# A change to a kernel

A Trainium2 kernel in raw Bass. Each change is traced through the code before it is run; then its result is given, and at the end why.

## The inputs

From the reference program:

~~~python
kernel_name = 'mk_adj_ffn_d2_adj_r2_8d6247'
~~~

The reference program's inputs, by name, type and shape:

~~~text
x: float32 [2048, 128]
adj: float32 [2048, 2048]
L0_gnn_w: float32 [128, 128]
L0_ffn_gate_w: float32 [128, 16]
L0_ffn_gate_b: float32 [16]
L0_ffn_w1: float32 [16, 128, 256]
L0_ffn_b1: float32 [16, 256]
L0_ffn_w2: float32 [16, 256, 128]
L0_ffn_b2: float32 [16, 128]
L0_ffn_gamma: float32 [128]
L0_ffn_beta: float32 [128]
L1_gnn_W_proj: float32 [128, 128]
L1_gnn_b_proj: float32 [128]
L1_gnn_W_gcn: float32 [128, 128]
L1_gnn_b_gcn: float32 [128]
L1_ffn_gate_w: float32 [128, 16]
L1_ffn_gate_b: float32 [16]
L1_ffn_w1: float32 [16, 128, 256]
L1_ffn_w2: float32 [16, 128, 256]
L1_ffn_w3: float32 [16, 256, 128]
~~~

## The kernel

This version passes the check below. Parts that the changes do not touch are left out, as marked.

~~~python
import concourse.bass as bass
from concourse import mybir
from contextlib import ExitStack
class Count:
    def __init__(self, engine, sem):
        self.engine, self.sem, self.n = engine, sem, 0
    def inc(self, instruction):
        instruction.then_inc(self.sem, 1)
        self.n += 1
    def wait(self):
        self.engine.wait_ge(self.sem, self.n)
def gnn_moe_gnn_moe_kernel(
    nc: bass.Bass,
    x: bass.AP,
    adj: bass.AP,
    L0_gnn_w: bass.AP,
    L0_ffn_gate_w: bass.AP,
    L0_ffn_gate_b: bass.AP,
    L0_ffn_w1: bass.AP,
    L0_ffn_b1: bass.AP,
    L0_ffn_w2: bass.AP,
    L0_ffn_b2: bass.AP,
# ... lines 23 to 34 left out
):
    f32, bf16 = mybir.dt.float32, mybir.dt.bfloat16
    i32, u32 = mybir.dt.int32, mybir.dt.uint32
    ALU = mybir.AluOpType
    ACT = mybir.ActivationFunctionType
    ENG = mybir.EngineType
    AX = mybir.AxisListType.X
    P = 128
    N, D = x.shape
    E, _, F = L0_ffn_w1.shape
    NT = N // P
    GT = 4
    NG = NT // GT
    GW = GT * P
    UNITS = [(0, 4), (4, 4), (8, 4), (12, 2), (14, 2)]
    NU = len(UNITS)
    MIXED = [(0, 2), (2, 2), (4, 4), (8, 4), (12, 4)]
    NM = len(MIXED)
    K = 2
    TOP = 350
    EPS = 1e-5
    C = K * GT
    RUN = N + P
    SLOTS = (K * N + E * (P - 1)) // P
    MAIN = K * N // P + E // 2 + 2
    RING = 4
    FH = F // P
    ROW = D + 2
    NOBODY = float(2 ** 20)
    LEAD = 8
    UP, DOWN = 2, 4
    FILTER_FROM, FILTER_TO = DOWN, MAIN
    WIDE_UNITS, CHUNKS = 3, 3 * NT
    EARLY = CHUNKS - (FILTER_TO - FILTER_FROM)
    ctx = ExitStack()
    with ctx:
        def sb(name, shape, dt=f32):
            return ctx.enter_context(nc.sbuf_tensor(name, shape, dt))
        def sem(name):
            return ctx.enter_context(nc.semaphore(name))
# ... lines 75 to 79 left out
        xres = sb("xres", [P, NT, D])
        xagg = sb("xagg", [P, NT, D])
# ... lines 82 to 88 left out
        ident = sb("ident", [P, P])
# ... lines 90 to 108 left out
        b1T = sb("b1T", [P, FH, E])
        deg = sb("deg", [P, NT])
        dis = sb("dis", [P, NT])
# ... lines 112 to 116 left out
        neg_half = sb("neg_half", [P, GT])
# ... lines 118 to 120 left out
        rstd = sb("rstd", [P, NT])
        shift = sb("shift", [P, NT])
# ... lines 123 to 155 left out
        b1_rows = slot_flat[0:E, 0:F]
# ... lines 157 to 160 left out
        EC = E * C
        def per_unit(u):
            n = UNITS[u][1]
            c = K * n
            ec = E * c
            flat = scratch[:, 128:192].bitcast(bf16)[:, 0:ec]
            return (n, c, ec, scratch[:, 0:n * E].rearrange("p (t e) -> p t e", t=n),
                    scratch[:, 64:64 + 8 * n].rearrange("p (t n) -> p t n", t=n),
                    scratch[:, 96:96 + 8 * n].bitcast(u32).rearrange("p (t n) -> p t n", t=n),
                    flat, flat.rearrange("p (e k t) -> p e k t", e=E, k=K))
# ... lines 171 to 177 left out
        bank = [ctx.enter_context(nc.psum_tensor(f"bank{n}", [P, 512], f32)) for n in range(8)]
        dispatched = nc.dram_tensor("dispatched", (E * RUN, ROW), f32, kind="Internal").ap()
        expert_out = nc.dram_tensor("expert_out", (K * N, D), f32, kind="Internal").ap()
        def pair(name):
            return [sem(f"{name}{l}") for l in range(2)]
        x_in = sem("x_in")
        small_in = sem("small_in")
# ... lines 185 to 191 left out
        b1_turned = sem("b1_turned")
        b1_ready = sem("b1_ready")
        adj_turned = sem("adj_turned")
        adjT_dve = sem("adjT_dve")
        adjT_act = sem("adjT_act")
        deg_ready = sem("deg_ready")
# ... lines 198 to 267 left out
        SMALL_LOADS = 13
        block = ctx.enter_context(nc.Block())
        def dve_blocks(t):
            return 2 - t % 2
        def dve_evicted(t):
            return sum(dve_blocks(r) for r in range(t))
        def routing_bank(u):
            return bank[(0, 1, 2, 1, 3)[u]]
        def sum_bank(u):
            return bank[(0, 1, 2, 3, 0)[u]][:, 0:UNITS[u][1] * P]
        def load_runs(engine, kind, l, experts):
            engine.wait_ge(consts, 1)
            engine.wait_ge(runs_known[l], 1)
            _, run_ends = nc.values_load_multi_w_load_instructions(
                run_end[0:1, experts[0]:experts[-1] + 1], engines=[kind], min_val=0, max_val=E * RUN - P,
                skip_runtime_bounds_check_because="an expert has at most N tokens of its run's N + P rows")
            for run_at in run_ends:
                engine.dma_start(dispatched[bass.ds(run_at, P), :], fill_rows[:]).then_inc(filled[l], 16)
        def piece(k):
            j, c = divmod(k, WIDE_UNITS)
            return adjT[:, j, c * GW:(c + 1) * GW]
        def late_piece(j):
            return adjT[:, j, WIDE_UNITS * GW:N]
        def window(table, kind, s, lo, hi, largest):
            _, values = nc.values_load_multi_w_load_instructions(
                table[0:1, bass.ds(s + (LEAD + lo), hi - lo)], engines=[kind], min_val=0, max_val=largest,
                skip_runtime_bounds_check_because="the vector engine clamps the tables' entries")
            return values
        def all_slots(table, kind, largest):
            half = MAIN // 2
            return window(table, kind, 0, 0, half, largest) + window(table, kind, half, 0, MAIN - half, largest)
        def run_slots(step, depth, held=None):
            for s in range(MAIN + depth):
                step(s, s, s, s // RING, s % RING, held)
        def live(lo, hi, back):
            return lo - back >= 0 and hi - back < MAIN
        def rounds(i, h, back):
            return i + (h - back) // RING, (h - back) % RING
        def is_beyond(engine):
            return engine.value_load(beyond[0:1, 0:1], min_val=0, max_val=1)
        def free_count(k, more):
            return k + 1 if len(more) == 1 else k + 1 + more[0]
        def beyond_main(engine, more, step):
            with engine.If(more[-1] > 0):
                with engine.Fori(MAIN, SLOTS) as s:
                    step(s, s - MAIN if len(more) == 1 else s - MAIN + more[0] * (SLOTS - MAIN))
        @block.sync
        def _(sp):
            more, exceeded = [], []
            for r in range(RING):
                sp.dma_start(nat[:, r, :], adj[r * P:(r + 1) * P, :]).then_inc(nat_in[r], 16)
                if r == 0:
                    sp.dma_start(xres[:], x.rearrange("(t p) d -> p t d", p=P)).then_inc(x_in, 16)
            with sp.Fori(1, NT // RING) as i:
                for r in range(RING):
                    sp.wait_ge(adj_turned, (i * RING + r - RING + 1) * GT)
                    sp.wait_ge(deg_ready, i * RING + r - RING + 1)
                    sp.wait_ge(nnz_ready, i * RING + r - RING + 1)
                    sp.dma_start(nat[:, r, :], adj[bass.ds((i * RING + r) * P, P), :]).then_inc(nat_in[r], 16)
# ... lines 327 to 335 left out
            ]:
                sp.dma_start(dst, src).then_inc(small_in, 16)
            sp.wait_ge(adj_turned, NT * GT)
            sp.wait_ge(deg_ready, NT)
            sp.wait_ge(nnz_ready, NT)
            sp.dma_start(w2_0, L0_ffn_w2.rearrange("e (h p) d -> p e h d", p=P)).then_inc(down_w_in[0], 16)
            def slots(l):
                load_runs(sp, ENG.SP, l, range(0, E // 2))
                def step(s, lo, hi, i, h, rows):
                    if live(lo, hi, 0):
                        if lo >= RING:
                            sp.wait_ge(row_turned[l], s - RING + 1)
                            sp.wait_ge(early_ready[l], s - RING + 1)
                        if isinstance(s, int) and s == 0:
                            sp.wait_ge(filled[l], 16 * E)
                            sp.wait_ge(scattered[l], 16 * K * NT)
                        sp.dma_start(slot_in[:, h, :],
                                     dispatched[bass.ds(rows[s], P), :]).then_inc(row_in[l][h], 16)
# ... lines 354 to 360 left out
                def one_more(s, k):
                    sp.wait_ge(x_free, free_count(k, more))
                    row, = window(slot_row, ENG.SP, s, 0, 1, E * RUN - P)
                    expert, = window(slot_expert, ENG.SP, s, 0, 1, E - 1)
                    sp.dma_start(slot_in[:, 0, :], dispatched[bass.ds(row, P), :]).then_inc(x_row_in, 16)
                    w = L0_ffn_w1.rearrange("e d f -> d e f") if l == 0 else w12_1.rearrange("p e w f -> p e (w f)")
                    sp.dma_start(up_w[l][:, 0:1, :], w[:, bass.ds(expert, 1), :]).then_inc(x_up_w_in, 16)
# ... lines 368 to 387 left out
            for g in range(NG):
                sp.wait_ge(combined[1], g + 1)
                sp.dma_start(out[g * GW:(g + 1) * GW, :].rearrange("(t p) d -> p t d", p=P),
                             xres[:, g * GT:(g + 1) * GT, :]).then_inc(stored, 16)
            sp.wait_ge(stored, 16 * NG)
        @block.gpsimd
        def _(pool):
            more = []
            G = nc.gpsimd
# ... lines 397 to 409 left out
            ]:
                steps.inc(ins)
            steps.wait()
            for ins in [
                G.affine_select(out=ident[:], in_=ident[:], compare_op=ALU.is_equal, fill=0.0,
# ... lines 415 to 425 left out
            ]:
                steps.inc(ins)
            steps.wait()
            G.memset(flag[:], 0).then_inc(consts, 1)
            def send_tokens(l):
                for u, (t0, n) in enumerate(UNITS):
                    pool.wait_ge(routed[l], u + 1)
                    for t in range(t0, t0 + n):
                        for k in range(K):
                            G.indirect_dma_start(
                                out=dispatched, out_offset=bass.IndirectOffsetOnAxis(ap=pos[:, k, t:t + 1], axis=0),
                                in_=xmoe[:, t, :], in_offset=None).then_inc(scattered[l], 16)
            last_row = pool.to_reg(K * N - 1)
            def return_rows(l):
                pool.wait_ge(slots_known[l], 1)
                def step(s, lo, hi, i, h, _):
                    if live(lo, hi, 0):
                        pool.wait_ge(early_ready[l], s + 1)
                        pool.wait_ge(out_ready[l], s + 1)
                        G.indirect_dma_start(
                            out=expert_out, out_offset=bass.IndirectOffsetOnAxis(ap=early[:, s:s + 1], axis=0),
                            in_=slot_out[:, h, :], in_offset=None, bounds_check=last_row,
                            oob_is_err=False).then_inc(row_out[l][h], 16)
                def carry(cell, signal):
                    G.tensor_tensor(carrier[:, cell:cell + 1], fill_rows[:, 0:1], fill_rows[:, 0:1],
                                    ALU.add).then_inc(signal, 1)
                def one_more(s, k):
                    pool.wait_ge(x_free, free_count(k, more))
                    pool.wait_ge(x_early, k + 1)
                    G.tensor_tensor(dest[:, 0:1], early[:, bass.ds(s, 1)], fill_rows[:, 0:1].bitcast(i32),
                                    ALU.add).then_inc(x_dest, 1)
                    pool.wait_ge(x_dest, k + 1)
                    pool.wait_ge(x_out_ready, k + 1)
                    carry(0, x_may_send)
                    G.indirect_dma_start(
                        out=expert_out, out_offset=bass.IndirectOffsetOnAxis(ap=dest[:, 0:1], axis=0),
                        in_=slot_out[:, 0, :], in_offset=None, bounds_check=last_row,
                        oob_is_err=False).then_inc(x_row_out, 16)
                    pool.wait_ge(x_may_send, k + 1)
                    pool.wait_ge(x_row_out, 16 * (k + 1))
                    carry(1, x_free)
                more.append(is_beyond(pool))
                run_slots(step, 0)
                with pool.If(more[-1] > 0):
                    for h in range(RING):
                        pool.wait_ge(row_out[l][h], 16 * len(range(h, MAIN, RING)))
                    carry(1, x_free)
                beyond_main(pool, more, one_more)
                with pool.If(more[-1] > 0):
                    done = SLOTS - MAIN
                    pool.wait_ge(x_free, free_count(done if l == 0 else more[0] * done + done, more))
                    carry(0, x_finished[l])
            def scale_and_shift(t0, n, signal):
                r, v = rstd[:, t0:t0 + n], shift[:, t0:t0 + n]
                steps.inc(G.tensor_scalar(v, mv[:, t0:t0 + n, 1], EPS, None, ALU.add))
                steps.wait()
                steps.inc(G.tensor_tensor(r, v, neg_half[:, 0:n], ALU.pow))
                steps.wait()
                steps.inc(G.tensor_tensor(v, mv[:, t0:t0 + n, 0], r, ALU.mult))
                steps.wait()
                G.tensor_scalar(v, v, -1.0, None, ALU.mult).then_inc(signal, 1)
            for g in range(NG):
                r, d, m = (a[:, g * GT:(g + 1) * GT] for a in (rstd, dis, shift))
                pool.wait_ge(input_stats_ready, g + 1)
                steps.inc(G.tensor_scalar(m, mv[:, g * GT:(g + 1) * GT, 1], EPS, None, ALU.add))
                steps.wait()
                steps.inc(G.tensor_tensor(r, m, neg_half[:], ALU.pow))
                pool.wait_ge(deg_ready, (g + 1) * GT)
                steps.inc(G.tensor_scalar(d, deg[:, g * GT:(g + 1) * GT], 1.0, None, ALU.add))
                steps.wait()
                steps.inc(G.tensor_tensor(d, d, neg_half[:], ALU.pow))
                steps.wait()
                steps.inc(G.tensor_tensor(r, r, d, ALU.mult))
                steps.wait()
                steps.inc(G.tensor_tensor(m, mv[:, g * GT:(g + 1) * GT, 0], r, ALU.mult))
                steps.wait()
                G.tensor_scalar(m, m, -1.0, None, ALU.mult).then_inc(xs_scale, 1)
                pool.wait_ge(xs_scale, g + 1)
                for t in range(g * GT, (g + 1) * GT):
                    last = G.tensor_scalar(xagg[:, t, :], xres[:, t, :], rstd[:, t:t + 1], shift[:, t:t + 1],
                                           ALU.mult, ALU.add)
                last.then_inc(xs_ready, 1)
            def unit_scales(l):
                for u in (0, 1):
                    pool.wait_ge(unit_stats, 2 * l + u + 1)
                    scale_and_shift(UNITS[u][0], UNITS[u][1], stats_ready[l])
            unit_scales(0)
            send_tokens(0)
            return_rows(0)
            pool.wait_ge(xn_ready[0], 3)
            pool.wait_ge(xn_small, 2)
            for t0, n in MIXED:
                xg = xres[:, t0:t0 + n, :]
                steps.inc(G.tensor_tensor(xg, xg, beta[:, :].unsqueeze(1).to_broadcast([P, n, D]), ALU.add))
            steps.wait()
            for m, (t0, n) in enumerate(MIXED):
                pool.wait_ge(mix_stats, m + 1)
                r, v = rstd[:, t0:t0 + n], shift[:, t0:t0 + n]
                steps.inc(G.tensor_scalar(v, mv[:, t0:t0 + n, 1], EPS, None, ALU.add))
                steps.wait()
                G.tensor_tensor(r, v, neg_half[:, 0:n], ALU.pow).then_inc(mix_scale, 1)
                pool.wait_ge(mix_scale, m + 1)
                pool.wait_ge(xn1_stats, m + 1)
                scale_and_shift(t0, n, xn1_scale)
            unit_scales(1)
            send_tokens(1)
            return_rows(1)
        @block.scalar
        def _(act):
            more = []
            for t in range(NT):
                act.wait_ge(nat_in[t % RING], (t // RING + 1) * 16)
                nc.scalar.activation(junkA, nat[:, t % RING, :], ACT.Copy,
                                     accum_out=deg[:, t:t + 1]).then_inc(deg_ready, 1)
                for q in range(dve_blocks(t), GT):
                    act.wait_ge(adj_turned, t * GT + q + 1)
                    nc.scalar.copy(adjT[:, q * GT:(q + 1) * GT, t * P:(t + 1) * P],
                                   bank[4 + q][:, :].rearrange("p (a b) -> p a b", a=GT)).then_inc(adjT_act, 1)
                act.wait_ge(deg_ready, t + 1)
            def aggregated_out(l, u):
                source, copy = sum_bank(u), wide[:, u % 2, 0:UNITS[u][1] * P]
                act.wait_ge(agg_done[l], u + 1)
                if u >= 2:
                    act.wait_ge(z_done[l], u - 1)
                if l == 0:
                    nc.scalar.copy(copy, source).then_inc(agg_out[l], 1)
                else:
                    nc.scalar.activation(copy, source, ACT.Relu, bias=gcn_b[:, 0:1]).then_inc(agg_out[l], 1)
            def elu_halves(u):
                t0, n = UNITS[u]
                act.wait_ge(z_done[0], u + 1)
                if u >= 1:
                    act.wait_ge(elu_used, 2 * u)
                z = bank[4 + u % 2]
                for t in range(n):
                    scale = dis[:, t0 + t:t0 + t + 1]
                    nc.scalar.activation(tmpA[:, t * P:(t + 1) * P], z[:, t * P:(t + 1) * P], ACT.Relu, scale=scale)
                    last = nc.scalar.activation(tmpB[:, t * P:(t + 1) * P], z[:, t * P:(t + 1) * P], ACT.Exp,
                                                scale=scale)
                last.then_inc(elu_parts, 1)
            def tokens_out(l, u):
                t0, n = UNITS[u]
                act.wait_ge(stats_ready[l], u + 1)
                for t in range(t0, t0 + n):
                    last = nc.scalar.activation(xmoe[:, t, 0:D], xres[:, t, :], ACT.Identity,
                                                bias=shift[:, t:t + 1], scale=rstd[:, t:t + 1])
                last.then_inc(xn_ready[l], 1)
            def xnT_out(l, u):
                n = UNITS[u][1]
                act.wait_ge(xn_turned[l], u + 1)
                if u >= 2:
                    act.wait_ge(logits_done[l], u - 1)
                nc.scalar.copy(xnT[u % 2][:, 0:n * P], bank[6 + u % 2][:, 0:n * P]).then_inc(xnT_ready[l], 1)
            def gap_exponent(l):
                act.wait_ge(gap_ready[l], NU)
                nc.scalar.activation(gap[:], gap[:], ACT.Exp).then_inc(gap_exp[l], 1)
                load_runs(act, ENG.Activation, l, range(E // 2, E))
            def filter_piece(k, a):
                act.wait_ge(squared, k + 1)
                nc.scalar.activation(a, a, ACT.Tanh).then_inc(filtered, 1)
# ... lines 586 to 604 left out
            def gatesT_out(g):
                act.wait_ge(gates_turned, g + 1)
                if g >= 2:
                    act.wait_ge(bias_done, g - 1)
                nc.scalar.copy(gatesT[g % 2], bank[4 + g % 2][0:E, :]).then_inc(gatesT_ready, 1)
            def up_weights(l, i, h, expert):
                w = L0_ffn_w1.rearrange("e d f -> d e f") if l == 0 else w12_1.rearrange("p e w f -> p e (w f)")
                act.dma_start(up_w[l][:, h:h + 1, :], w[:, bass.ds(expert, 1), :]).then_inc(up_w_in[l][h], 16)
            def first_up_weights(l):
                half = MAIN // 2
                held = window(slot_expert, ENG.Activation, 0, 0, half, E - 1)
                for s in range(UP):
                    up_weights(l, 0, s, held[s])
                return held + window(slot_expert, ENG.Activation, half, 0, MAIN - half, E - 1)
            def row_to_send(s, lo, i, h):
                ri, rh = rounds(i, h, DOWN)
                act.wait_ge(down_done[1], s - DOWN + 1)
                if lo - DOWN >= RING:
                    act.wait_ge(row_out[1][rh], 16 * ri)
                nc.scalar.copy(slot_out[:, rh, :], bank[6 + (h - DOWN) % 2][:, 0:D]).then_inc(out_ready[1], 1)
# ... lines 625 to 639 left out
            fl = act.value_load(flag[0:1, 0:1], min_val=0, max_val=N)
            act.wait_ge(b1_ready, 1)
            more.append(is_beyond(act))
            held = first_up_weights(0)
            run_slots(step0, DOWN, held)
            def one_more0(s, k):
                expert, = window(slot_expert, ENG.Activation, s, 0, 1, E - 1)
                act.wait_ge(x_up_done, k + 1)
                for f in range(FH):
                    last = nc.scalar.activation(hidT[:, 0, f * P:(f + 1) * P], bank[2][:, f * P:(f + 1) * P],
                                                ACT.Relu, bias=b1T[:, f, bass.ds(expert, 1)])
                last.then_inc(x_hidT_ready, 1)
# ... lines 652 to 664 left out
            def next_tokens(m):
                t0, n = MIXED[m]
                act.wait_ge(xn1_scale, m + 1)
                for t in range(t0, t0 + n):
                    last = nc.scalar.activation(xagg[:, t, :], xres[:, t, :], ACT.Identity,
                                                bias=shift[:, t:t + 1], scale=rstd[:, t:t + 1])
                last.then_inc(xn1_ready, 1)
            def next_turned(m):
                n = MIXED[m][1]
                act.wait_ge(xn1_turned, m + 1)
                nc.scalar.copy(wide[:, 0, 0:n * P], bank[4][:, 0:n * P]).then_inc(xn1T_ready, 1)
            def next_hidden(m):
                n = MIXED[m][1]
                act.wait_ge(proj_done, m + 1)
                nc.scalar.activation(wide[:, 1, 0:n * P], bank[5][:, 0:n * P], ACT.Tanh,
                                     bias=proj_b[:, 0:1]).then_inc(h2_ready, 1)
            def next_features(m):
                t0, n = MIXED[m]
                act.wait_ge(feat_done, m + 1)
                nc.scalar.copy(xagg[:, t0:t0 + n, :],
                               bank[6][:, 0:n * P].rearrange("p (a b) -> p a b", a=n)).then_inc(feat_ready, 1)
            def late_filter(first, end):
                for j in range(first, end):
                    filter_piece(CHUNKS + j, late_piece(j))
# ... lines 689 to 722 left out
            def step1(s, lo, hi, i, h, experts):
                if live(lo, hi, DOWN):
                    row_to_send(s, lo, i, h)
                if live(lo, hi, UP):
                    b = (h - UP) % 2
                    act.wait_ge(up_done[1], s - UP + 1)
                    if lo - UP >= 2:
                        act.wait_ge(hidT_ready[1], s - UP - 1)
                    nc.scalar.activation(silu[:, b, :], bank[2 + b][:, 0:F], ACT.Silu).then_inc(silu_ready, 1)
                if live(lo, hi, -UP):
                    up_weights(1, *rounds(i, h, -UP), experts[s + UP])
# ... lines 734 to 738 left out
            def one_more1(s, k):
                act.wait_ge(x_up_done, k + 1)
                nc.scalar.activation(silu[:, 0, :], bank[2][:, 0:F], ACT.Silu).then_inc(x_silu, 1)
                act.wait_ge(x_down_done, k + 1)
                nc.scalar.copy(slot_out[:, 0, :], bank[6][:, 0:D]).then_inc(x_out_ready, 1)
            beyond_main(act, more, one_more1)
        @block.vector
        def _(dve):
            more = []
            V = nc.vector
            steps = Count(dve, dve_step)
            def run(ins):
                steps.inc(ins)
                steps.wait()
            def rsqrt(y, v, add, n=GT):
                root_v, root_t = root_v4[:, 0:n], root_t4[:, 0:n]
                run(V.tensor_scalar(root_v, v, add, None, ALU.add))
                run(V.tensor_scalar(y.bitcast(i32), root_v.bitcast(i32), -0.5, float(0x5F3759DF),
                                    ALU.mult, ALU.add))
                for _ in range(3):
                    run(V.tensor_tensor(root_t, y, y, ALU.mult))
                    run(V.scalar_tensor_tensor(out=root_t, in0=root_t, scalar=-0.5, in1=root_v,
                                               op0=ALU.mult, op1=ALU.mult))
                    run(V.scalar_tensor_tensor(out=y, in0=root_t, scalar=1.5, in1=y,
                                               op0=ALU.add, op1=ALU.mult))
            signalled = {}
            def layer_stats(src, t0, signal=None, n=GT):
                for t in range(n):
                    steps.inc(V.bn_stats(stats[:, t, :], src[:, t0 + t, :]))
                steps.wait()
                for t in range(n):
                    last = V.bn_aggr(mv[:, t0 + t, :], stats[:, t, :])
                    if signal is None or t < n - 1:
                        steps.inc(last)
                    else:
                        last.then_inc(signal, 1)
                steps.wait()
                if signal is not None:
                    signalled[signal] = signalled.get(signal, 0) + 1
                    dve.wait_ge(signal, signalled[signal])
            for g in range(NG):
                for r in range(RING):
                    t = g * RING + r
                    dve.wait_ge(nat_in[r], (g + 1) * 16)
                    V.tensor_scalar(junkV, nat[:, r, :], 0.0, 0.0, ALU.is_gt, ALU.add,
                                    accum_out=nnz[:, t:t + 1]).then_inc(nnz_ready, 1)
                    for q in range(dve_blocks(t)):
                        dve.wait_ge(adj_turned, t * GT + q + 1)
                        V.tensor_copy(adjT[:, q * GT:(q + 1) * GT, t * P:(t + 1) * P],
                                      bank[4 + q][:, :].rearrange("p (a b) -> p a b", a=GT)).then_inc(adjT_dve, 1)
                    dve.wait_ge(nnz_ready, t + 1)
                    if t == 0:
                        dve.wait_ge(x_in, 16)
                        layer_stats(xres, 0, input_stats_ready)
                if g < NG - 1:
                    layer_stats(xres, (g + 1) * GT, input_stats_ready)
            run(V.tensor_scalar(over[:], nnz[:], float(TOP), None, ALU.is_gt))
            steps.inc(V.tensor_reduce(over_any[:], over[:], AX, ALU.max))
            dve.wait_ge(b1_turned, 1)
            V.tensor_copy(b1T[:, :, :], bank[4][:, 0:FH * E].rearrange("p (f e) -> p f e", f=FH)).then_inc(b1_ready, 1)
            def residual(l, u):
                t0, n = UNITS[u]
                xg = xres[:, t0:t0 + n, :]
                z = bank[4 + u % 2][:, 0:n * P].rearrange("p (t d) -> p t d", t=n)
                if l == 1:
                    dve.wait_ge(z_done[l], u + 1)
                    V.tensor_tensor(xg, z, xg, ALU.add).then_inc(z_used, 1)
                    dve.wait_ge(z_used, u + 1)
                    return
                relu, exp = tmpA[:, 0:n * P], tmpB[:, 0:n * P]
                dve.wait_ge(elu_parts, u + 1)
                V.scalar_tensor_tensor(out=relu, in0=exp, scalar=1.0, in1=relu, op0=ALU.min,
                                       op1=ALU.add).then_inc(elu_used, 1)
                dve.wait_ge(elu_used, 2 * u + 1)
                V.scalar_tensor_tensor(out=xg, in0=relu.rearrange("p (t d) -> p t d", t=n), scalar=-1.0, in1=xg,
                                       op0=ALU.add, op1=ALU.add).then_inc(elu_used, 1)
                dve.wait_ge(elu_used, 2 * u + 2)
            def statistics(l, u):
                t0, n = UNITS[u]
                if u < 2:
                    layer_stats(xres, t0, unit_stats, n)
                    return
                layer_stats(xres, t0, None, n)
                rsqrt(rstd[:, t0:t0 + n], mv[:, t0:t0 + n, 1], EPS, n)
                dve.wait_ge(stats_ready[l], u)
                V.scalar_tensor_tensor(out=shift[:, t0:t0 + n], in0=mv[:, t0:t0 + n, 0], scalar=-1.0,
                                       in1=rstd[:, t0:t0 + n], op0=ALU.mult,
                                       op1=ALU.mult).then_inc(stats_ready[l], 1)
            def small_tokens(l, u):
                t0, n = UNITS[u]
                dve.wait_ge(stats_ready[l], u + 1)
                for t in range(t0, t0 + n):
                    last = V.tensor_scalar(xmoe[:, t, 0:D], xres[:, t, :], rstd[:, t:t + 1], shift[:, t:t + 1],
                                           ALU.mult, ALU.add)
                last.then_inc(xn_small, 1)
            def gate_unit(l, u):
# ... lines 835 to 839 left out
                for t in range(n):
                    steps.inc(V.max(out=top[:, t, :], in_=logits[:, t, :]))
                steps.wait()
                for t in range(n):
                    steps.inc(V.max_index(out=topi[:, t, :], in_max=top[:, t, :], in_values=logits[:, t, :]))
                steps.wait()
                steps.inc(V.tensor_copy(chosen[:, :, t0:t0 + n], topi[:, :, 0:K].rearrange("p t k -> p k t")))
                steps.wait()
                for k in range(K):
                    V.tensor_tensor(onehot[:, :, k, :], iota_e[:, :].unsqueeze(2).to_broadcast([P, E, n]),
# ... lines 850 to 876 left out
            def plan_slots(l):
# ... lines 878 to 897 left out
                steps.inc(V.tensor_scalar(se_f[:], bank[5][:, 0:SLOTS], float(E - 1), None, ALU.min))
                steps.wait()
                V.tensor_scalar(slot_expert[0:1, LEAD:LEAD + SLOTS], bank[5][0:1, 0:SLOTS], float(E - 1), None,
                                ALU.min).then_inc(slots_known[l], 1)
            def token_weights(l):
                dve.wait_ge(gap_exp[l], 1)
                run(V.tensor_scalar(wsum[:], gap[:], 1.0, None, ALU.add))
                run(V.reciprocal(wk[:, 0, :], wsum[:]))
                run(V.tensor_tensor(wk[:, 1, :], wk[:, 0, :], gap[:], ALU.mult))
                steps.inc(V.tensor_tensor(swap[:, 0, :], chosen[:, 0, :], chosen[:, 1, :], ALU.is_gt))
                steps.inc(V.tensor_tensor(swap[:, 1, :], chosen[:, 0, :], chosen[:, 1, :], ALU.is_le))
                steps.wait()
                for k in range(K):
                    run(V.tensor_tensor(wsum[:], swap[:, 1 - k, :], wk[:, 0, :], ALU.mult))
                    run(V.tensor_tensor(wrow[:, k, :], swap[:, k, :], wk[:, 1, :], ALU.mult))
                    run(V.tensor_tensor(wrow[:, k, :], wrow[:, k, :], wsum[:], ALU.add))
            def square_piece(a):
                V.scalar_tensor_tensor(out=a, in0=a, scalar=0.0, in1=a, op0=ALU.max,
                                       op1=ALU.mult).then_inc(squared, 1)
            def combine(l, g, t0, n, acc):
                dve.wait_ge(tok_in[l][g], 16)
                for k in range(K):
# ... lines 920 to 927 left out
                    if k == 0:
                        steps.wait()
                steps.wait()
                dve.wait_ge(combined[l], g + 1)
            run(V.tensor_copy(base[:], base0[:]))
# ... lines 933 to 968 left out
            def bias_in(g):
                dve.wait_ge(bias_done, g + 1)
                steps.inc(V.tensor_tensor(xagg[:, g * GT:(g + 1) * GT, :],
                                          bank[g][:, :].rearrange("p (t d) -> p t d", t=GT),
                                          xmoe[:, g * GT:(g + 1) * GT, 0:D], ALU.add))
            def row_to_send(s, lo, i, h):
                ri, rh = rounds(i, h, DOWN)
                dve.wait_ge(down_done[0], s - DOWN + 1)
                if lo - DOWN >= RING:
                    dve.wait_ge(row_out[0][rh], 16 * ri)
                V.tensor_copy(slot_out[:, rh, :], bank[6 + (h - DOWN) % 2][:, 0:D]).then_inc(out_ready[0], 1)
            def row_arrived(l, s, lo, i, h):
                dve.wait_ge(row_turned[l], s + 1)
                V.tensor_copy(slotT[:, h % 2, :], bank[h % 2][:, 0:P]).then_inc(rowT_ready[l], 1)
                dve.wait_ge(row_in[l][h], 16 * (i + 1))
                V.scalar_tensor_tensor(out=early[:, bass.ds(s, 1)], in0=slot_in[:, h, D + 1:D + 2],
                                       scalar=se_f[:, bass.ds(s, 1)], in1=slot_in[:, h, D:D + 1],
                                       op0=ALU.is_equal, op1=ALU.add).then_inc(early_ready[l], 1)
            def step0(s, lo, hi, i, h, _):
                if live(lo, hi, DOWN):
                    row_to_send(s, lo, i, h)
                if live(lo, hi, 0):
                    row_arrived(0, s, lo, i, h)
                if lo >= FILTER_FROM and hi < FILTER_TO:
                    square_piece(piece(EARLY + s - FILTER_FROM))
            def row_beyond(l, s, k):
                dve.wait_ge(x_row_turned, k + 1)
                V.tensor_copy(slotT[:, 0, :], bank[0][:, 0:P]).then_inc(x_rowT_ready, 1)
                dve.wait_ge(x_row_in, 16 * (k + 1))
                V.scalar_tensor_tensor(out=early[:, bass.ds(s, 1)], in0=slot_in[:, 0, D + 1:D + 2],
                                       scalar=se_f[:, bass.ds(s, 1)], in1=slot_in[:, 0, D:D + 1],
                                       op0=ALU.is_equal, op1=ALU.add).then_inc(x_early, 1)
            def one_more0(s, k):
                row_beyond(0, s, k)
                dve.wait_ge(x_down_done, k + 1)
                V.tensor_copy(slot_out[:, 0, :], bank[6][:, 0:D]).then_inc(x_out_ready, 1)
# ... lines 1005 to 1016 left out
                    def chained(ins):
                        ins.then_inc(exact_step, 1)
                        k[0] += 1
                        dve.wait_ge(exact_step, r * per + k[0])
                        V.memset(over[:, 1:2], 0.0)
# ... lines 1022 to 1048 left out
            for g in range(NG - 1):
                bias_in(g)
            steps.wait()
            for m, (t0, n) in enumerate(MIXED):
                if m == 1:
# ... lines 1054 to 1056 left out
                for t in range(t0, t0 + n):
                    steps.inc(V.scalar_tensor_tensor(out=xagg[:, t, :], in0=xagg[:, t, :], scalar=mv[:, t, 0:1],
                                                     in1=gamma[:], op0=ALU.subtract, op1=ALU.mult))
                steps.wait()
                dve.wait_ge(mix_scale, m + 1)
                for t in range(t0, t0 + n):
                    steps.inc(V.scalar_tensor_tensor(out=xres[:, t, :], in0=xagg[:, t, :], scalar=rstd[:, t:t + 1],
                                                     in1=xres[:, t, :], op0=ALU.mult, op1=ALU.add))
                steps.wait()
                layer_stats(xres, t0, xn1_stats, n)
            dve.wait_ge(xn1_scale, NM)
# ... lines 1068 to 1096 left out
            def step1(s, lo, hi, i, h, _):
                if live(lo, hi, UP):
                    b = (h - UP) % 2
                    dve.wait_ge(silu_ready, s - UP + 1)
                    if lo - UP >= 2:
                        dve.wait_ge(down_done[1], s - UP - 1)
                    V.tensor_tensor(hidT[:, b, :], silu[:, b, :], bank[2 + b][:, F:2 * F],
                                    ALU.mult).then_inc(hidT_ready[1], 1)
                if live(lo, hi, 0):
                    row_arrived(1, s, lo, i, h)
            def one_more1(s, k):
                row_beyond(1, s, k)
                dve.wait_ge(x_silu, s - (MAIN - 1))
                V.tensor_tensor(hidT[:, 0, :], silu[:, 0, :], bank[2][:, F:2 * F],
                                ALU.mult).then_inc(x_hidT_ready, 1)
# ... lines 1112 to 1118 left out
        def _(pe):
            more = []
            T = nc.tensor
            pe.wait_ge(consts, 1)
            def products(g, tiles, first, last):
                return [lambda j=j: T.matmul(bank[g][:], xagg[:, j, :], adjT[:, j, g * GW:(g + 1) * GW],
                                             start=(j == first), stop=(j == last)) for j in tiles]
            def adj_rows(g, beside):
                for r in range(RING):
                    t = g * RING + r
                    pe.wait_ge(nat_in[r], (g + 1) * 16)
                    for q in range(GT):
                        if t >= 1:
                            mine = dve_blocks(t - 1)
                            if q < mine:
                                pe.wait_ge(adjT_dve, dve_evicted(t - 1) + q + 1)
                            else:
                                pe.wait_ge(adjT_act, GT * (t - 1) - dve_evicted(t - 1) + q - mine + 1)
                        for b in range(GT):
                            last = T.transpose(bank[4 + q][:, b * P:(b + 1) * P],
                                               nat[:, r, (q * GT + b) * P:(q * GT + b + 1) * P], ident[:])
                        last.then_inc(adj_turned, 1)
                        at = r * GT + q
                        if at == GT and beside:
                            all_in(g - 1)
                        if at >= GT:
                            steps = GT * (RING - 1)
                            for go in beside[(at - GT) * len(beside) // steps:(at - GT + 1) * len(beside) // steps]:
                                go()
            def all_in(g):
                rows = (g + 1) * RING
                pe.wait_ge(adjT_dve, dve_evicted(rows))
                pe.wait_ge(adjT_act, GT * rows - dve_evicted(rows))
                pe.wait_ge(xs_ready, g + 1)
            beside = []
            for g in range(NG):
                adj_rows(g, beside)
                beside = [go for i in range(min(g + 1, 2))
                          for go in products(i, range(0 if i == g else g * GT, (g + 1) * GT), 0, NT)]
            all_in(NG - 1)
            def to_token_major(l, u):
                n = UNITS[u][1]
                pe.wait_ge(agg_out[l], u + 1)
                if u >= 2 and l == 0:
                    pe.wait_ge(elu_parts, u - 1)
                if u >= 2 and l == 1:
                    pe.wait_ge(z_used, u - 1)
                for b in range(n):
                    o, a = bank[4 + u % 2][:, b * P:(b + 1) * P], wide[:, u % 2, b * P:(b + 1) * P]
                    last = T.matmul(o, a, gnn_w[:], start=True, stop=True) if l == 0 else T.transpose(o, a, ident[:])
                last.then_inc(z_done[l], 1)
            def turn_tokens(l, u):
                t0, n = UNITS[u]
                if u < 3:
                    pe.wait_ge(xn_ready[l], u + 1)
                else:
                    pe.wait_ge(xn_small, 2 * l + u - 2)
                if u >= 2:
                    pe.wait_ge(xnT_ready[l], u - 1)
                for b in range(n):
                    last = T.transpose(bank[6 + u % 2][:, b * P:(b + 1) * P], xmoe[:, t0 + b, 0:D], ident[:])
                last.then_inc(xn_turned[l], 1)
            def gate_logits(l, u):
                pe.wait_ge(xnT_ready[l], u + 1)
                for b in range(UNITS[u][1]):
                    last = T.matmul(routing_bank(u)[:, b * E:(b + 1) * E], xnT[u % 2][:, b * P:(b + 1) * P],
                                    gate_w[l][:], start=True, stop=True)
                last.then_inc(logits_done[l], 1)
            def count_ranks(l, u):
                ec, m = per_unit(u)[2], per_unit(u)[6]
                b = routing_bank(u)
                pe.wait_ge(onehot_ready[l], K * (u + 1))
                if l == 0 and u == 2:
                    T.matmul(b[:, 400:401], ones[:], over_any[:], start=True, stop=True)
                T.matmul(b[:, 128:128 + ec], not_before[:], m, start=True, stop=True)
                T.matmul(b[:, 256:256 + ec], ones[:], m, start=True, stop=True).then_inc(ranks_done[l], 1)
            def replicate_plan(l):
                pe.wait_ge(plan_ready, l + 1)
                T.matmul(bank[5][:, 0:2 * SLOTS], ones[:], by_slot, start=True,
                         stop=True).then_inc(plan_turned, 1)
            def unit_product(l, u, j, last):
                t0, n = UNITS[u]
                if u == NU - 1 and j == 0:
                    pe.wait_ge(routed[l], 1)
                if last and l == 0:
                    for t in range(n):
                        T.matmul(sum_bank(u)[:, t * P:(t + 1) * P], xagg[:, t0 + t, :], ident[:],
                                 start=False, stop=False)
                product = T.matmul(sum_bank(u), xagg[:, j, :], adjT[:, j, t0 * P:(t0 + n) * P],
                                   start=(j == 0), stop=last)
                if last:
                    product.then_inc(agg_done[l], 1)
            held_flag = []
            def slots(l):
                w_down = w2_0 if l == 0 else w3_1
                up = F if l == 0 else 2 * F
                def step(s, lo, hi, i, h, experts):
                    if live(lo, hi, DOWN):
                        b = (h - DOWN) % 2
                        pe.wait_ge(hidT_ready[l], s - DOWN + 1)
                        if lo - DOWN >= 2:
                            pe.wait_ge(out_ready[l], s - DOWN - 1)
                        for f in range(FH):
                            last = T.matmul(bank[6 + b][:, 0:D], hidT[:, b, f * P:(f + 1) * P],
                                            w_down[:, bass.ds(experts[s - DOWN], 1), f, :],
                                            start=(f == 0), stop=(f == FH - 1))
                        last.then_inc(down_done[l], 1)
                    if live(lo, hi, UP):
# ... lines 1227 to 1236 left out
                    if live(lo, hi, 0):
                        pe.wait_ge(row_in[l][h], 16 * (i + 1))
                        if lo >= 2:
                            pe.wait_ge(rowT_ready[l], s - 1)
                        T.transpose(bank[h % 2][:, 0:P], slot_in[:, h, 0:D], ident[:]).then_inc(row_turned[l], 1)
                pe.wait_ge(slots_known[l], 1)
                pe.wait_ge(down_w_in[l], 16)
# ... lines 1244 to 1247 left out
                def one_more(s, k):
                    expert, = window(slot_expert, ENG.PE, s, 0, 1, E - 1)
                    pe.wait_ge(x_row_in, 16 * (k + 1))
                    T.transpose(bank[0][:, 0:P], slot_in[:, 0, 0:D], ident[:]).then_inc(x_row_turned, 1)
                    pe.wait_ge(x_rowT_ready, k + 1)
                    pe.wait_ge(x_up_w_in, 16 * (k + 1))
                    for f in range(up // P):
                        last = T.matmul(bank[2][:, f * P:(f + 1) * P], up_w[l][:, 0, f * P:(f + 1) * P],
                                        slotT[:, 0, :], start=True, stop=True)
                    last.then_inc(x_up_done, 1)
                    pe.wait_ge(x_hidT_ready, k + 1)
                    for f in range(FH):
                        last = T.matmul(bank[6][:, 0:D], hidT[:, 0, f * P:(f + 1) * P],
                                        w_down[:, bass.ds(expert, 1), f, :], start=(f == 0), stop=(f == FH - 1))
                    last.then_inc(x_down_done, 1)
                beyond_main(pe, more, one_more)
            pe.wait_ge(small_in, 16 * SMALL_LOADS)
            for f in range(FH):
                last = T.transpose(bank[4][:, f * E:(f + 1) * E], b1_rows[:, f * P:(f + 1) * P], ident[0:E, 0:E])
            last.then_inc(b1_turned, 1)
            pe.wait_ge(b1_ready, 1)
            done = 0
            todo = [(u, j, j == NT - 1) for u in range(NU) for j in range(0 if u >= 2 else NT - GT, NT)]
            def until(n):
                nonlocal done
                for u, j, last in todo[done:n]:
                    unit_product(0, u, j, last)
                done = max(done, n)
            until(5)
            to_token_major(0, 0)
            until(9)
            to_token_major(0, 1)
            until(14)
            turn_tokens(0, 0)
            until(15)
            gate_logits(0, 0)
            until(18)
            count_ranks(0, 0)
            turn_tokens(0, 1)
            until(19)
            gate_logits(0, 1)
            until(22)
            count_ranks(0, 1)
            until(28)
            to_token_major(0, 2)
# ... lines 1293 to 1345 left out
            def until1(n):
                nonlocal done, opened
                for u, j, last in todo[done:n]:
                    if opened < NM and j >= MIXED[opened][0]:
                        opened += 1
                        if opened == 1:
                            pe.wait_ge(filtered, CHUNKS)
                        pe.wait_ge(feat_ready, opened)
                    if u == WIDE_UNITS:
                        pe.wait_ge(filtered, CHUNKS + j + 1)
                    unit_product(1, u, j, last)
                done = max(done, n)
            def next_turn(m):
                t0, n = MIXED[m]
                pe.wait_ge(xn1_ready, m + 1)
                for b in range(n):
                    last = T.transpose(bank[4][:, b * P:(b + 1) * P], xagg[:, t0 + b, :], ident[:])
                last.then_inc(xn1_turned, 1)
            def next_proj(m):
                n = MIXED[m][1]
                pe.wait_ge(xn1T_ready, m + 1)
                T.matmul(bank[5][:, 0:n * P], proj_w[:], wide[:, 0, 0:n * P], start=True,
                         stop=True).then_inc(proj_done, 1)
            def next_feat(m):
                pe.wait_ge(h2_ready, m + 1)
                for b in range(MIXED[m][1]):
                    last = T.matmul(bank[6][:, b * P:(b + 1) * P], wide[:, 1, b * P:(b + 1) * P], gcn_w[:],
                                    start=True, stop=True)
                last.then_inc(feat_done, 1)
# ... lines 1375 to 1436 left out
_INS = ['x', 'adj', 'L0_gnn_w', 'L0_ffn_gate_w', 'L0_ffn_gate_b', 'L0_ffn_w1', 'L0_ffn_b1', 'L0_ffn_w2', 'L0_ffn_b2',
        'L0_ffn_gamma', 'L0_ffn_beta', 'L1_gnn_W_proj', 'L1_gnn_b_proj', 'L1_gnn_W_gcn', 'L1_gnn_b_gcn',
        'L1_ffn_gate_w', 'L1_ffn_gate_b', 'L1_ffn_w1', 'L1_ffn_w2', 'L1_ffn_w3']
_OUTS = [((2048, 128), 'float32')]
def kernel(**inputs):
# ... lines 1442 to 1447 left out
    for name in _INS:
        a = _np.ascontiguousarray(inputs[name])
        arrays[f"in_{name}_dram"] = a
        args.append(nc.dram_tensor(f"in_{name}_dram", a.shape, _mybir.dt.from_np(a.dtype), kind="ExternalInput").ap())
    for i, (shape, dtype) in enumerate(_OUTS):
        dt = _mybir.dt.from_np(_np.dtype(dtype))
        args.append(nc.dram_tensor(f"out_{i}_dram", shape, dt, kind="ExternalOutput").ap())
# ... lines 1455 to 1458 left out
~~~

## The check

Each version is built for the chip and then run in the instruction-level simulator with its race detector on. The run must end, and the outputs must be finite and agree with the reference within bounds. A version can fail by a data race, a semaphore race, a deadlock, NaN or inf, wrong values, a read of memory that it has not written, or a refusal by the build. The simulator fills memory that was never written with NaN and refuses most reads of bytes that still belong to an earlier tile. The race detector takes semaphore waits and drains, with what follows from them, as order. Queue order serves between TensorE's matmuls and transposes, except in the row-tile case below; on another engine it does not order a compute instruction's write after an earlier compute instruction's read, whatever the distance. It also counts as data races, when nothing orders them, two engines on one PSUM bank and 32-partition quadrant, reads included; two matmuls from different row tiles of one tiling mode into one bank and quadrant; and two Pool instructions in which different Q7 cores both read or both write the same 16 partitions, the cores being counted from each operand's start partition. A wait on an engine's compute instruction covers its earlier compute instructions. Most reads of SBUF or PSUM bytes last written under another tensor's name are refused, padding included.

## Change 1, to the kernel above

~~~diff
--- before.py
+++ after.py
@@ -485,25 +485,30 @@
                 steps.wait()
                 G.tensor_scalar(v, v, -1.0, None, ALU.mult).then_inc(signal, 1)
             for g in range(NG):
-                r, d, m = (a[:, g * GT:(g + 1) * GT] for a in (rstd, dis, shift))
+                r, m = (a[:, g * GT:(g + 1) * GT] for a in (rstd, shift))
                 pool.wait_ge(input_stats_ready, g + 1)
                 steps.inc(G.tensor_scalar(m, mv[:, g * GT:(g + 1) * GT, 1], EPS, None, ALU.add))
                 steps.wait()
                 steps.inc(G.tensor_tensor(r, m, neg_half[:], ALU.pow))
-                pool.wait_ge(deg_ready, (g + 1) * GT)
-                steps.inc(G.tensor_scalar(d, deg[:, g * GT:(g + 1) * GT], 1.0, None, ALU.add))
-                steps.wait()
-                steps.inc(G.tensor_tensor(d, d, neg_half[:], ALU.pow))
-                steps.wait()
-                steps.inc(G.tensor_tensor(r, r, d, ALU.mult))
                 steps.wait()
                 steps.inc(G.tensor_tensor(m, mv[:, g * GT:(g + 1) * GT, 0], r, ALU.mult))
                 steps.wait()
                 G.tensor_scalar(m, m, -1.0, None, ALU.mult).then_inc(xs_scale, 1)
                 pool.wait_ge(xs_scale, g + 1)
                 for t in range(g * GT, (g + 1) * GT):
-                    last = G.tensor_scalar(xagg[:, t, :], xres[:, t, :], rstd[:, t:t + 1], shift[:, t:t + 1],
-                                           ALU.mult, ALU.add)
+                    steps.inc(G.tensor_scalar(xagg[:, t, :], xres[:, t, :], rstd[:, t:t + 1], shift[:, t:t + 1],
+                                              ALU.mult, ALU.add))
+                for lo, n in ((0, GT),) if g < NG - 1 else ((0, GT - 1), (GT - 1, 1)):
+                    t0 = g * GT + lo
+                    pool.wait_ge(deg_ready, t0 + n)
+                    steps.inc(G.tensor_scalar(dis[:, t0:t0 + n], deg[:, t0:t0 + n], 1.0, None, ALU.add))
+                    steps.wait()
+                    steps.inc(G.tensor_tensor(dis[:, t0:t0 + n], dis[:, t0:t0 + n], neg_half[:, 0:n], ALU.pow))
+                    steps.wait()
+                    for t in range(t0, t0 + n):
+                        last = G.tensor_scalar(xagg[:, t, :], xagg[:, t, :], dis[:, t:t + 1], None, ALU.mult)
+                        if t < (g + 1) * GT - 1:
+                            steps.inc(last)
                 last.then_inc(xs_ready, 1)
             def unit_scales(l):
                 for u in (0, 1):
@@ -533,10 +538,16 @@
         @block.scalar
         def _(act):
             more = []
-            for t in range(NT):
+            def degrees(t):
                 act.wait_ge(nat_in[t % RING], (t // RING + 1) * 16)
                 nc.scalar.activation(junkA, nat[:, t % RING, :], ACT.Copy,
                                      accum_out=deg[:, t:t + 1]).then_inc(deg_ready, 1)
+            for t in range(NT):
+                if t < NT - 1:
+                    degrees(t)
+                if t == NT - 2:
+                    act.wait_ge(deg_ready, t + 1)
+                    degrees(t + 1)
                 for q in range(dve_blocks(t), GT):
                     act.wait_ge(adj_turned, t * GT + q + 1)
                     nc.scalar.copy(adjT[:, q * GT:(q + 1) * GT, t * P:(t + 1) * P],
@@ -1150,11 +1161,22 @@
                 pe.wait_ge(adjT_dve, dve_evicted(rows))
                 pe.wait_ge(adjT_act, GT * rows - dve_evicted(rows))
                 pe.wait_ge(xs_ready, g + 1)
+            def own_tokens(u):
+                t0, n = UNITS[u]
+                for t in range(n):
+                    T.matmul(sum_bank(u)[:, t * P:(t + 1) * P], xagg[:, t0 + t, :], ident[:],
+                             start=False, stop=False)
             beside = []
             for g in range(NG):
                 adj_rows(g, beside)
                 beside = [go for i in range(min(g + 1, 2))
                           for go in products(i, range(0 if i == g else g * GT, (g + 1) * GT), 0, NT)]
+            own_tokens(0)
+            pe.wait_ge(small_in, 16 * SMALL_LOADS)
+            for f in range(FH):
+                last = T.transpose(bank[4][:, f * E:(f + 1) * E], b1_rows[:, f * P:(f + 1) * P], ident[0:E, 0:E])
+            last.then_inc(b1_turned, 1)
+            own_tokens(1)
             all_in(NG - 1)
             def to_token_major(l, u):
                 n = UNITS[u][1]
@@ -1200,10 +1222,8 @@
                 t0, n = UNITS[u]
                 if u == NU - 1 and j == 0:
                     pe.wait_ge(routed[l], 1)
-                if last and l == 0:
-                    for t in range(n):
-                        T.matmul(sum_bank(u)[:, t * P:(t + 1) * P], xagg[:, t0 + t, :], ident[:],
-                                 start=False, stop=False)
+                if last and l == 0 and u >= 2:
+                    own_tokens(u)
                 product = T.matmul(sum_bank(u), xagg[:, j, :], adjT[:, j, t0 * P:(t0 + n) * P],
                                    start=(j == 0), stop=last)
                 if last:
@@ -1261,11 +1281,6 @@
                                         w_down[:, bass.ds(expert, 1), f, :], start=(f == 0), stop=(f == FH - 1))
                     last.then_inc(x_down_done, 1)
                 beyond_main(pe, more, one_more)
-            pe.wait_ge(small_in, 16 * SMALL_LOADS)
-            for f in range(FH):
-                last = T.transpose(bank[4][:, f * E:(f + 1) * E], b1_rows[:, f * P:(f + 1) * P], ident[0:E, 0:E])
-            last.then_inc(b1_turned, 1)
-            pe.wait_ge(b1_ready, 1)
             done = 0
             todo = [(u, j, j == NT - 1) for u in range(NU) for j in range(0 if u >= 2 else NT - GT, NT)]
             def until(n):
@@ -1274,6 +1289,7 @@
                     unit_product(0, u, j, last)
                 done = max(done, n)
             until(5)
+            pe.wait_ge(b1_ready, 1)
             to_token_major(0, 0)
             until(9)
             to_token_major(0, 1)
~~~

### Trace

1. The hunks, in order.
 - Pool, input scaling: `dis` leaves `rstd`. `xagg` is first written as `xres*rstd+shift`, then multiplied in place by `dis`. The last group is split into 3 + 1 tiles. Touches `rstd`, `shift`, `dis`, `deg`, `xagg`, `deg_ready`, `xs_ready` and Pool's `steps`.
 - Scalar: `degrees(t)` is split out, and row 15's degree is taken at t = 14. Touches `nat`, `junkA`, `deg`, `deg_ready`, `nat_in`.
 - PE, before the last `all_in`: adds `own_tokens(0)`, the `small_in` wait, the b1 transposes into `bank[4]` with `b1_turned`, and `own_tokens(1)`. Banks 0, 1 and 4.
 - PE, `unit_product`: the identity matmuls remain only for u >= 2.
 - PE, later: the old b1 block and its `b1_ready` wait are removed, and the `b1_ready` wait returns after `until(5)`.

2. Pool, values. Before, r was rstd·dis and m was -mean·rstd·dis. Now xagg = (x·rstd - mean·rstd)·dis, the same product. `r` is followed by `steps.wait()` before `m` reads it. `m` is closed by `pool.wait_ge(xs_scale, g + 1)` before `shift` is read. The values agree up to rounding.

3. Pool, order inside a group. Does the in-place multiply read `xagg` before it is written? At g = 0 the four `xagg` writes each do `steps.inc`, then the `dis` add does so too. The following `steps.wait()` counts all five, and the next one counts `pow`. The multiply therefore sees finished `xagg` and `dis`. At g = 3 the first chunk has t0 = 12, n = 3, waits `deg_ready` 15, and all its multiplies (12, 13, 14) do `steps.inc`. The second chunk has t0 = 15, n = 1 and waits 16; its multiply is not counted by `steps` and takes `then_inc(xs_ready, 1)`. For g < 3 tiles up to 4g+2 are counted, and the last takes `xs_ready`. No instruction gets two increments, and `xs_ready` still rises once per group.

4. Pool, legality. `dis[:, t:t + 1]` is a per-partition scalar in SBUF, `neg_half[:, 0:n]` fits within GT columns, and no PSUM operand appears. Scalar's `elu_halves` reads `dis` after `z_done[0]`, which follows PE's `all_in(NG - 1)` wait on `xs_ready` 4. That increment sits on a Pool instruction later than every `dis` write, so this read is ordered.

5. Scalar, `degrees`. t = 0..13 run as before, each ending in `act.wait_ge(deg_ready, t + 1)`. At t = 14: degrees(14), wait 15, degrees(15), then row 14's copies, then wait 15 again. At t = 15: copies only, then wait 16. The `junkA` writes are separated by the wait of 15. Can degrees(15) block for ever, since row 14's evictions now sit behind it? It waits `nat_in[3]` >= 64. SP's load of row 15 needs `adj_turned` 48, `deg_ready` 12 and `nnz_ready` 12, all from rows up to 11, which precede t = 14. It does not depend on row 14's copies, so there is no cycle.

6. PE, `own_tokens` early. Are the accumulation groups open? `products(0, 0..3)` runs during adj_rows(1) with `start=(j == 0)` in bank 0; bank 1 gets j = 0 during adj_rows(2). By the end of adj_rows(3), j = 0..11 have been issued in both. `own_tokens(0)` adds tiles 0-3 to bank 0 and `own_tokens(1)` adds tiles 4-7 to bank 1 with `start=False`. These tiles were ready at `xs_ready` 1 and 2, which `all_in(0)` and `all_in(1)` waited for. `todo` then adds j = 12..15, and j = 15 stops. The sums are complete, and the u < 2 identity matmuls are not doubled because of `u >= 2`.

7. PE, b1 transposes moved: who still uses bank 4? adj_rows(3) at t = 15, q = 0 writes the whole of `bank[4]` with four transposes and raises `adj_turned` to 61. Its eviction is on DVE, since `dve_blocks(15)` = 1: `dve.wait_ge(adj_turned, t * GT + q + 1)`, then `V.tensor_copy(adjT[:, 0:4, ...], bank[4 + q]...)`, incrementing `adjT_dve` to 24 (`dve_evicted(16)` = 8·2 + 8·1).

8. Which PE waits stand between that transpose and the new write to bank 4? In row 15, q = 0 waits `adjT_dve` 22, q = 1 waits 23 (both row 14), and q = 2 and 3 wait `adjT_act` 36 and 37 (row 14). The `beside` products of adj_rows(3) waited only in `all_in(2)`, that is rows up to 11. `own_tokens(0)` has no wait. Then comes `pe.wait_ge(small_in, 16 * SMALL_LOADS)`, and the transposes write `bank[4][:, f * E:(f + 1) * E]`. A wait of `adjT_dve` >= 24 occurs only in `all_in(NG - 1)`, now placed after these transposes. Formerly it stood before them.

9. Could `small_in` carry the order indirectly? The loads are issued by SP after row 15's load, whose printed waits reach `adj_turned` 48, `deg_ready` 12 and `nnz_ready` 12. SP's wait on `adj_turned` NT*GT comes after the small loads. None of these stems from DVE's 24th eviction. The head of the load list is partly left out, but its printed tail is a list of destination and source pairs with one `dma_start` each. The only other waits PE makes are on row 14, and DVE's row 14 evictions precede its row 15 one. No path leads from the DVE read to the PE write.

10. Can the two really meet? DVE must run row 15's `nnz` pass over 2048 elements before that copy, while PE goes on through q = 1..3 and four matmuls. The Trainium skill's PSUM page says a TensorE write and a VectorE read of one bank and quadrant at once raise a collision, and asks for semaphores by bank. Here it is also a plain write after read on the same columns 0..FH*E of bank 4: if PE wins, part of row 15's adjacency block is overwritten. Since the detector uses order rather than luck, the pair is reported on any schedule.

11. The moved `b1_ready` wait: between the b1 transposes and `to_token_major(0, 0)`, PE writes only banks 0 and 1, `until(5)` covering u = 0 and the first trip of u = 1. The wait then comes before bank 4 is written again, so DVE's `b1T` read is protected. This place closes.

12. Weighing. Scaling, degree order, accumulation and the later `b1_ready` wait all hold. The b1 transposes overwrite bank 4 with no wait for DVE's eviction of row 15, block 0, because they now precede `all_in(NG - 1)`. The forecast is a data race on PSUM bank 4 between PE and DVE, ahead of any wrong value it might cause.

Verdict before the run: it fails with a data race (chance of passing: 5 in 100).

### Result

The version failed with a data race.

~~~text
PsumBankConflict: PSUM bank conflict (core 0): PE WRITE(bank4) and the earlier DVE READ(bank4) both use PSUM bank 4, partitions 0-31, and nothing orders them: the earlier instruction is DVE instruction #72 and engine PE is only synchronized with DVE instructions through #70.
Prior Instruction I-4340 : DVE TensorCopy wait:S[adj_turned]>=61 out=[dt.float32@adjT_set+1920:[[32768, 128], [2048, 4], [1, 128]]] in=[dt.float32@bank4_set:[[512, 128], [1, 512]]]  update:S[adjT_dve]++1
Current Instruction I-6977 :  PE Matmult wait:S[small_in]>=208 out=[dt.float32@bank4_set:[[512, 128], [1, 16]]] in=[dt.float32@ident_set:[[128, 16], [1, 16]], dt.float32@slot_in_set:[[520, 16], [1, 128]]] start_tensor_calc=True stop_tensor_calc=True is_transpose=True tile_size=(32, 128) tile_position=(0, 0) 
~~~

## Trying a fix

Steps 7 to 9 found this: the `adj_turned` 61 copy, DVE #72, is row 15's block 0, making `adjT_dve` 24; PE's wait of 23 covers #70. Waiting for 24 before the transposes closes it without `all_in`'s `xs_ready` wait, which the change moves them ahead of.

~~~diff
--- before.py
+++ after.py
@@ -1174,4 +1174,5 @@
             own_tokens(0)
             pe.wait_ge(small_in, 16 * SMALL_LOADS)
+            pe.wait_ge(adjT_dve, dve_evicted(NT))
             for f in range(FH):
                 last = T.transpose(bank[4][:, f * E:(f + 1) * E], b1_rows[:, f * P:(f + 1) * P], ident[0:E, 0:E])
~~~

`dve_evicted(NT)` is 24, the count after DVE's last eviction, so its read of bank 4 precedes the b1 write. That eviction needs only `adj_turned` 61, raised earlier by PE, and DVE asks for `b1_turned` only afterwards, so no cycle forms. `b1_ready` still guards the next use of bank 4. A fault in left-out lines, hidden by this early stop, is the main remaining risk. Chance of passing: 90 in 100.

The patched version passed the check.

The run confirms, in the simulator and not on a chip, that waiting for DVE's 24th eviction cures the fault; no hunk was tested alone. The try's "needs only `adj_turned` 61" leaves out DVE's earlier queue, such as `nat_in[3]` 64; none of the printed waits there depends on PE work behind the new wait, so still no cycle forms. What is given up: `own_tokens(1)`, behind the new wait, is held too, though it writes only bank 1 and could stand before it.

## Why change 1 failed

Two engines on one PSUM bank and quadrant need an order; the check states the rule, and the Trainium skill's PSUM page gives a hardware error and wrong data. Before the change the wait in `all_in(NG - 1)` stood ahead of the transposes and gave that order. A chip could be harmed too: an early transpose also overwrites adjacency columns not yet copied. Chip not run.

The trace in hindsight. The forecast was right, and by the real cause: step 8 decided it, and its counts hold on a recount. Step 9 is false in "The only other waits PE makes are on row 14": `adj_rows(3)` also waits on `nat_in`, and its `all_in(2)` waits for `adjT_dve` 18, `adjT_act` 30 and `xs_ready` 3. None of these reaches 24, so the conclusion stands. Step 8 also lists q = 0's wait for 22 among the waits after that transpose, though it stands before it, and step 10's "four matmuls" leaves out the three `beside` products that row 15 issues; neither changes the verdict. Step 9 also rested on the partly left-out head of the load list; the message settles that `small_in` >= 208 gives no order after the copy. The pass of the patched version settles, for the simulator, the doubts of steps 3, 5 and 6 on order inside a group, degree order and accumulation. It bears out step 11 as well, since the patched version keeps b1 in bank 4 and the moved `b1_ready` wait.

To carry over. When PE work is hoisted above a wait such as `all_in(NG - 1)`, check for each PSUM bank it writes whether the skipped wait was the one covering another engine's last access, read or write, to the same quadrants of that bank. Count the highest value still awaited, and look for any other chain of waits that gives the order.
